# A change to a kernel

A Trainium2 kernel in raw Bass. Each change is traced through the code before it is run; then its result is given, and at the end why.

## The inputs

The reference program's inputs, by name, type and shape:

~~~text
L0_attn_x: float32 [4, 1024, 128]
L0_attn_ln_gamma: float32 [128]
L0_attn_ln_beta: float32 [128]
L0_attn_w_qkv: float32 [128, 384]
L0_attn_b_qkv: float32 [384]
L0_attn_w_out: float32 [128, 128]
L0_attn_b_out: float32 [128]
L0_ffn_W_fc: float32 [512, 128]
L0_ffn_W_proj: float32 [128, 512]
L1_attn_Wq: float32 [128, 128]
L1_attn_bq: float32 [128]
L1_attn_Wk: float32 [128, 128]
L1_attn_bk: float32 [128]
L1_attn_Wv: float32 [128, 128]
L1_attn_bv: float32 [128]
L1_attn_Wo: float32 [128, 128]
L1_attn_bo: float32 [128]
L1_ffn_cn_w1: float32 [128, 128]
L1_ffn_cn_b1: float32 [128]
L1_ffn_cn_w2: float32 [128, 64]
L1_ffn_cn_b2: float32 [64]
L1_ffn_cn_w3: float32 [64, 32]
L1_ffn_cn_b3: float32 [32]
L1_ffn_cn_w4: float32 [32, 1]
L1_ffn_cn_b4: float32 [1]
L1_ffn_gc_w1: float32 [128, 64]
L1_ffn_gc_b1: float32 [64]
L1_ffn_gc_w2: float32 [64, 32]
L1_ffn_gc_b2: float32 [32]
L1_ffn_gc_w3: float32 [32, 1]
L1_ffn_gc_b3: float32 [1]
L1_ffn_adaptive_range: float32 [1]
~~~

## The kernel

This version passes the check below. Parts that the changes do not touch are left out, as marked.

~~~python
from contextlib import ExitStack
import numpy as np
import concourse.bass as bass
from concourse import mybir
F32 = mybir.dt.float32
# ... lines 6 to 11 stand in the diff
P = 128
B, T, C = 4, 1024, 128
H, D = 16, 8
N = B * T
NT = N // P
BT = T // P
HALF = 512
HT = HALF // P
G = 4
# ... lines 21 to 41 left out
    "b3": [P, 1], "g1": [C, H1], "g2": [H1, H2], "g3": [H2, 1], "gb1": [H1, 1], "gb2": [H2, 1],
    "scalars": [P, 3],
}
# ... lines 45 to 67 stand in the diff
def after_first(eng, count, body):
    body(0)
# ... lines 70 to 81 left out
        ins = nc.tensor.matmul(out[c:c + COLUMN, :], weight[:, c:c + COLUMN], rows, start=start, stop=stop, tile_position=(0, c))
    return ins
class Chain:
    def __init__(self, eng, sem, base=0):
        self.eng, self.sem, self.base, self.n = eng, sem, base, 0
    def mark(self, ins):
        self.n += 1
        ins.then_inc(self.sem, 1)
    def wait(self):
        self.eng.wait_ge(self.sem, self.base + self.n)
    def after(self, ins):
        self.mark(ins)
        self.wait()
# ... lines 95 to 101 left out
RING = 4
CUT = HALF // 2
SLOTS = 3
PER = BT * NG * 2
W9 = D + 1
WX = 3 * W9
KN = 32
# ... lines 109 to 111 left out
def build(nc, a):
    x_t = a["L0_attn_x"].rearrange("b (t p) c -> p (b t) c", p=P)
    out_t = a["out"].rearrange("b (t p) c -> p (b t) c", p=P)
    with ExitStack() as ctx:
        def sb(name, shape, dt=F32):
            return ctx.enter_context(nc.sbuf_tensor(name, shape, dt))
# ... lines 118 to 137 left out
        for name in ("x_first", "x_second", "x_rest", "cn_zeroed", "cn_in", "zeroed", "made", "stored00", "stored01", "stored02",
                     "stored03", "stored10", "stored11", "wo_in", "w1_in", "ext_kept"):
            s[name] = ctx.enter_context(nc.semaphore(name))
        s["staged"] = [[ctx.enter_context(nc.semaphore(f"staged{n}{gp}")) for gp in range(2)] for n in range(2)]
        with ExitStack() as ctx0:
            def sb0(name, shape, dt=F32):
                return ctx0.enter_context(nc.sbuf_tensor(name, shape, dt))
# ... lines 145 to 212 left out
def v_columns(v_ps, vt, bv, hf, s2):
    def by_head(ap):
        return ap.rearrange("p t (g s j d) -> p (t g) s j d", g=2, s=2, j=G)[:, :, s2, :, :]
    at = 2 * W9 * s2
    return (vt[:, HT * hf:HT * hf + HT, :, :, at:at + D].rearrange("p t g j d -> p (t g) j d"),
            by_head(v_ps[:, :].rearrange("p (t c) -> p t c", c=C)), by_head(bv[:, :, :]))
def spread(pool, s, b):
    for s2 in range(2):
        by_head = s["xn"][:, BT * b:BT * b + BT, :].rearrange("p t (g s j d) -> p (t g) s j d", g=2, s=2, j=G)[:, :, s2, :, :]
        at = 2 * W9 * s2
        ins = pool.tensor_copy(s["vt"][b % 2][:, :, :, :, at:at + D].rearrange("p t g j d -> p (t g) j d"), by_head)
    return ins
def prologue(nc, a, s, x_t):
    M = 2 * B
    with ExitStack() as ctx:
        def sb(name, shape, dt=F32):
# ... lines 229 to 235 stand in the diff
        fc, proj = sb("fc", [P, FC, C]), sb("proj", [P, FF])
        ext_bf = [sb(f"ext_bf{side}", [3 * H, T], BF16) for side in range(2)]
# ... lines 238 to 244 left out
        parts, ext = s["early"] + s["parts"], s["ext"]
# ... lines 246 to 259 left out
        with nc.Block() as block:
            @block.sync
            def _(sp):
# ... lines 263 to 290 left out
                for m in range(M - 2):
# ... lines 292 to 297 left out
                    if m == 3:
                        sp.wait_ge(ext_rdy, 1)
                        sp.dma_start(s["q_ext"][1].rearrange("r (b t) -> r b t", b=B),
                                     ext[0][0:3 * H, :].rearrange("r (o t) -> r o t", o=1).broadcast_to([3 * H, B, T])).then_inc(s["ext_kept"], 16)
                        sp.wait_ge(ext_rdy, 2)
                        sp.dma_start(s["k_ext"], ext[1][0:3 * H, :]).then_inc(s["ext_kept"], 16)
            @block.gpsimd
            def _(pool):
                constants_on_pool(nc, pool, s)
                pool.memset(s["head_of"][:, :], 0.0).then_inc(headed, 1)
                pool.wait_ge(headed, 1)
                for d in range(D):
                    pool.affine_select(out=s["head_of"][:, 0:H], in_=s["head_of"][:, 0:H], compare_op=ALU.not_equal, fill=1.0,
                                       base=-d, pattern=[[-D, H]], channel_multiplier=1).then_inc(headed, 1)
                    pool.wait_ge(headed, d + 2)
                pool.memset(s["cn"]["w3"][:, :], 0.0).then_inc(s["cn_zeroed"], 1)
                for n in range(2):
                    for s2 in range(2):
                        at = 2 * W9 * s2 + D
                        ins = pool.memset(s["vt"][n][:, :, :, :, at:at + 1], 1.0)
                ins.then_inc(v_preset, 1)
                pool.wait_ge(ext_in, 32)
                for z in range(2):
                    pool.tensor_copy(ext[z][0:3 * H, :], ext_bf[z][:, :]).then_inc(ext_rdy, 1)
                pool.wait_ge(rooted, 1)
                for m in range(6, M):
                    for t in range(HT):
                        n = HT * m + t
                        ins = pool.tensor_scalar(hs[:, n, :], s["x"][:, n, :], s["mean"][:, n:n + 1], rstd[:, 0, n:n + 1],
                                                 ALU.subtract, ALU.mult)
                    ins.then_inc(hs_late, 1)
            @block.scalar
            def _(act):
# ... lines 331 to 374 left out
            def _(dve):
# ... lines 376 to 402 left out
                def low_of(m, z):
                    hf = m % 2
                    dve.wait_ge(squared, 2 * m + z + 1)
                    nc.vector.scalar_tensor_tensor(parts[m % 4][:, z, 1, :], pq[hf][z][:, :], b_col[:, z:z + 1],
                                                   parts[m % 4][:, z, 0, :].bitcast(F32), ALU.add, ALU.subtract).then_inc(lo_rdy, 1)
                def peak_of(b):
                    dve.wait_ge(norm_ps, 2 * b + 2)
                    nc.vector.reduce_max(norms[:, b:b + 1], pn[:, :], axis=AX.X).then_inc(norm_in, 1)
# ... lines 411 to 414 left out
                for k in range(ROOT_STEPS):
                    root(0, BT, k)
                    ch.wait()
# ... lines 418 to 430 left out
                for k in range(ROOT_STEPS):
                    root(BT, FIRST, k)
                    spread_of(FIRST + k, FIRST + k + 1)
                    ch.wait()
# ... lines 435 to 443 left out
                for k in range(ROOT_STEPS):
                    root(FIRST, NT, k)
                    if k == 2:
                        dve.wait_ge(bv_in, 16)
# ... lines 448 to 453 stand in the diff
                ratios()
                normalized(5)
                for m in range(2, M):
# ... lines 457 to 463 stand in the diff
                        dve.wait_ge(misc_ps, 4 + hf)
                        if hf == 0:
                            dve.wait_ge(v_zero, 1)
                            dve.wait_ge(v_preset, 1)
                        for s2 in range(2):
                            dst, src, add = v_columns(misc, s["vt"][0], s["bv0"], hf, s2)
                            ins = nc.vector.tensor_tensor(dst, src, add, ALU.add)
# ... lines 471 to 482 left out
            def _(pe):
# ... lines 484 to 493 left out
                def norms_of(m):
# ... lines 495 to 498 left out
                    for z in range(2):
                        at = 2 * KN * hf + KN * z
# ... lines 501 to 537 left out
                            n = HT * (m - 5) + t
                            ins = nc.tensor.matmul(misc[:, t * C:(t + 1) * C], s["y"][:, n, :], w0[:, 2, :], start=True, stop=True)
                        ins.then_inc(misc_ps, 1)
# ... lines 541 to 547 stand in the diff
        def sb(name, shape, dt=F32):
            return ctx.enter_context(nc.sbuf_tensor(f"m{layer}_{name}", shape, dt))
        sem = Semaphores(nc, s["ctx"], f"m{layer}_")
# ... lines 551 to 561 left out
        copied, scored, limited, reduced, base_in, split, turned, row_in, out, again, early = (sem(x) for x in (
            "copied", "scored", "limited", "reduced", "base_in", "split", "turned", "row_in", "out", "again", "early"))
        def unit(b, gp, gs, qt):
            return b * (NG * BT) + gs * BT + qt + 2 * BT * gp
        with nc.Block() as block:
            @block.sync
            def _(sp):
                with sp.If(sp.value_load(s["flag"][0:1, 0:1], min_val=0, max_val=1) > 0):
                    sp.dma_start(base[:, :, :], a["q_shift"][layer]).then_inc(base_in, 16)
                    if layer == 0:
                        keep_last(sp, s, [early, early])
                        sp.wait_ge(early, 64)
                    for n in range(2 * (2 - layer)):
                        sp.wait_ge(s[f"stored{layer}{n}"], 32 * B if layer else 32 * (2 - n // 2))
                    for gp in range(1 + layer):
                        sp.wait_ge(s["staged"][layer][gp], 16 * LOADS)
                    with sp.Fori(0, B) as b:
                        for gp in range(2):
                            sp.wait_ge(used[gp], START + b)
                            load_pair(sp, s, layer, b, gp, staged[gp])
                    sp.wait_ge(row_in, START + NT)
                    sp.dma_start(s["q_ext"][layer], rows[:, :]).then_inc(out, 16)
                    sp.wait_ge(out, 16)
                    for gp in range(2):
                        load_pair(sp, s, layer, 0, gp, again)
                    sp.wait_ge(again, 2 * 16 * LOADS)
                with sp.Else():
                    sp.nop()
            @block.tensor
            def _(pe):
                with pe.If(pe.value_load(s["flag"][0:1, 0:1], min_val=0, max_val=1) > 0):
                    with pe.Fori(0, B) as b:
                        for gp in range(2):
                            with pe.Fori(0, 2) as gs:
                                with pe.Fori(0, BT) as qt:
                                    pe.wait_ge(copied, unit(b, gp, gs, qt) + 1)
                                    for i in range(G):
                                        part = slice(STACK * i, STACK * i + STACK)
                                        for k0 in range(0, T, HALF):
                                            ins = nc.tensor.matmul(sc[i][:, k0:k0 + HALF], q_now[part, :], k_now[part, k0:k0 + HALF],
                                                                   start=True, stop=True)
                                    ins.then_inc(scored, 1)
                    with pe.Fori(0, NT) as t:
                        pe.wait_ge(split, 6)
                        pe.wait_ge(row_in, START + t)
                        nc.tensor.transpose(sc[0][:, 0:P // 2].bitcast(BF16),
                                            parts[:, bass.ds(t, 1), :, :].rearrange("p o r h -> p (o r h)"),
                                            s["ident_bf"][:, :]).then_inc(turned, 1)
                with pe.Else():
                    pe.nop()
            @block.vector
            def _(dve):
                with dve.If(dve.value_load(s["flag"][0:1, 0:1], min_val=0, max_val=1) > 0):
# ... lines 615 to 623 left out
                    with dve.Fori(0, B) as b:
                        for gp in range(2):
                            with dve.Fori(0, 2) as gs:
                                with dve.Fori(0, BT) as qt:
# ... lines 628 to 630 left out
                                    group = bass.ds(gs + 2 * gp, 1)
                                    nc.vector.tensor_copy(q_now[:, :], q_st[:, group, bass.ds(qt * P, P)].rearrange("p o t -> p (o t)"))
                                    nc.vector.tensor_copy(k_now[:, :], k_st[:, group, :].rearrange("p o t -> p (o t)")).then_inc(copied, 1)
                                    dve.wait_ge(scored, now + 1)
                                    for i in range(G):
                                        source = sc[i]
                                        if causal:
# ... lines 638 to 640 left out
                                            nc.vector.tensor_tensor(masked[:, :], sc[i][:, :], allowed[:, bass.ds(qt * -P + (T - P), T)],
                                                                    ALU.add).then_inc(limited, 1)
# ... lines 643 to 670 left out
    work.update(stats=sb("stats", [P, HT, 6]), moments=sb("moments", [P, HT, 2]))
    return work
def half_norm_op(nc, chain, s, work, first, k):
# ... lines 674 to 677 left out
    chain.wait()
# ... lines 679 to 682 left out
        ins = nc.vector.tensor_scalar_add(work["var"][:, :], moments[:, :, 1], EPS)
    else:
        ins = root_step(nc, k - HT - 2, *(work[x][:, :] for x in ("var", "fix", "root", "rstd")))
# ... lines 686 to 688 left out
        ins = nc.vector.tensor_scalar(s["xs1"][:, HT * hf + n, :], s["x"][:, first + n, :], work["moments"][:, n, 0:1],
                                      work["rstd"][:, n:n + 1], ALU.subtract, ALU.mult)
# ... lines 691 to 731 left out
def first_attention(nc, a, s):
    S = B * PER
    ENDS = 2 * 2
    STEP_END = PER // ENDS
# ... lines 736 to 738 left out
        return next(n for n, one in enumerate(fills) if one[0:3] == (kind, b, hf))
    def pieces_at(pair):
        return [(n, kind, b, hf, pairs.index(pair), len(pairs)) for n, (kind, b, hf, pairs) in enumerate(fills)
                if pair in pairs]
    def place(t):
        b, r = divmod(t, PER)
        gp, r = divmod(r, 2 * STEP_END)
        qh, r = divmod(r, STEP_END)
        gs, kt = divmod(r, BT)
        return b, gp, qh, gs, kt
# ... lines 749 to 755 stand in the diff
        hidden = [own[:, f, :] for f in range(FC)]
        on, xs1, norms = s["on"], s["xs1"], s["norms1"]
# ... lines 758 to 760 left out
        mem = [s["ext"][0][:, HALF * n:HALF * n + HALF].rearrange("p (t c) -> p t c", c=C) for n in range(2)]
        count = sb("count", [P, HT, C])
        th = [s["ext"][1][:, HALF * hf:HALF * hf + HALF].rearrange("p (t c) -> p t c", c=C) for hf in range(2)]
        square = [sb(f"square{hf}", [P, 2, HALF], BF16) for hf in range(2)]
        work = half_norm_tiles(sb)
        scores = [ctx.enter_context(nc.psum_tensor(f"a0_sc{n}", [P, 2, HALF], F32)) for n in range(SLOTS)]
        o_ps = ctx.enter_context(nc.psum_tensor("a0_o", [P, HALF], F32))
        side = ctx.enter_context(nc.psum_tensor("a0_side", [P, HALF], F32))
        side_tiles = side[:, :].rearrange("p (t c) -> p t c", c=C)
        staged = s["staged"][0]
        scored, expd, pv_done = sem("scored"), sem("expd"), sem("pv_done")
# ... lines 772 to 781 left out
        with nc.Block() as block:
            @block.sync
            def _(sp):
                def load(b, gp):
                    last = PER * (b - 1) + 2 * STEP_END * (gp + 1) - 1
                    sp.wait_ge(scored, 2 * last + 2)
# ... lines 788 to 797 left out
                for name, slots, wait in (("L0_attn_w_out", s["wo_x"], s["wo_in"]), ("L1_attn_Wo", s["wo_x1"], s["w1_in"])):
                    by_slot = a[name].rearrange("(u j d) c -> j u d c", u=4, j=G)
                    for j in range(G):
                        sp.dma_start(slots[32 * j:32 * j + 32, :], by_slot[j]).then_inc(wait, 16)
# ... lines 802 to 821 left out
            def _(act):
                for t in range(S):
                    b, gp, qh, gs, kt = place(t)
                    if t >= RING:
                        act.wait_ge(pv_done, t - RING + 1)
                    for pair in range(2):
                        unit = 2 * t + pair
                        act.wait_ge(scored, unit + 1)
                        nc.scalar.activation(probs[t % RING][:, 2 * pair:2 * pair + 2, :], scores[unit % SLOTS][:, :, :],
                                             ACT.Exp).then_inc(expd, 1)
                    for hf, at in ((0, 42), (1, 62)):
                        if t % PER == at:
                            act.wait_ge(spiked, SPIKE_OPS * (2 * b + hf + 1))
                            nc.scalar.activation(th[hf][:, :, :], s["y"][:, tiles(b, hf), :], ACT.Tanh,
                                                 scale=GATE_SCALE).then_inc(th_rdy, 1)
            @block.gpsimd
            def _(pool):
                def update(b, hf):
                    pool.wait_ge(side_in, fill_index("mix", b, hf) + 1)
                    pool.wait_ge(gated, 2 * b + hf + 1)
                    pool.tensor_tensor(mix[hf][:, :, :], mix[hf][:, :, :], s["y"][:, tiles(b, hf), :], ALU.mult).then_inc(scaled, 1)
                    pool.wait_ge(scaled, 2 * b + hf + 1)
                    x = s["x"][:, tiles(b, hf), :]
                    pool.tensor_tensor(x, x, mix[hf][:, :, :], ALU.add).then_inc(updated, 1)
                def skips(b):
                    for hf in range(2):
                        pool.wait_ge(xs0_rdy, 2 * b + hf + 1)
                        skip = s["xn"][:, tiles(b, hf), :]
                        pool.tensor_tensor(skip, skip, s["bo"][:, 0:1, :].broadcast_to([P, HT, C]), ALU.add).then_inc(skip_rdy, 1)
                def squares(b, hf):
                    for f in range(FC):
                        pool.wait_ge(side_in, fill_index("fc", b, (hf, f)) + 1)
                        pool.tensor_tensor(hidden[f], hidden[f], hidden[f], ALU.mult).then_inc(hid_rdy, 1)
                def norm_squares(b, hf):
                    for z in range(2):
                        pool.wait_ge(side_in, fill_index("qk"[z], b, hf) + 1)
                        if b > 0:
                            pool.wait_ge(side_in, fill_index("norm", b - 1, hf) + 1)
                        high = parts[hf][:, z, 0, :].bitcast(F32)
                        pool.tensor_tensor(square[hf][:, z, :], high, high, ALU.mult).then_inc(sq_rdy, 1)
                for b in range(B):
                    if b > 0:
                        update(b - 1, 1)
                        skips(b)
                    squares(b, 0)
                    if b == 0:
                        pool.wait_ge(scaled_w, 1)
                        skips(b)
                    squares(b, 1)
                    if b > 0:
                        norm_squares(b - 1, 0)
                    update(b, 0)
                    if b > 0:
                        norm_squares(b - 1, 1)
            @block.vector
            def _(dve):
                ends, spike, norm1 = Chain(dve, end_link), Chain(dve, spiked), Chain(dve, ln1)
                def end(e):
                    t = turn[e % 2]
                    gp, hf = divmod(e % ENDS, 2)
                    dve.wait_ge(pv_done, STEP_END * e + STEP_END)
                    if e == 0:
                        dve.wait_ge(s["stored01"], 64)
                    nc.vector.transpose(t[:, :], o_ps[:, :]).then_inc(o_free, 1)
                    dve.wait_ge(o_free, e + 1)
                    gather(nc, ends, t[:, :], recip[:, :, :], s["gathered"][hf][:, :, :, :, :], gp)
                    if gp == 1:
                        ends.wait()
# ... lines 890 to 913 left out
                def extra(b, r):
# ... lines 915 to 939 left out
                    for hf, at, own in ((1, 6, b - 1), (0, 29, b)):
                        if 0 <= own < B and not (own == B - 1 and hf == 1):
                            first = BT * own + HT * hf
# ... lines 943 to 947 left out
                            if r == at + 2:
                                norm1.wait()
                                normed_half(nc, s, work, first, hf).then_inc(xs1_rdy, 1)
                def evacuate(n, kind, b, hf):
# ... lines 952 to 956 left out
                    elif kind == "y":
                        for t in range(HT):
                            at = BT * b + HT * hf + t
                            ins = nc.vector.tensor_scalar(s["y"][:, at, :], side_tiles[:, t, :], s["rho"][:, at:at + 1], None, ALU.mult)
                    elif kind == "v0":
                        if b >= 2:
                            dve.wait_ge(pv_done, PER * (b - 1))
                        for s2 in range(2):
                            dst, src, add = v_columns(side, vt[b % 2], s["bv0"], hf, s2)
# ... lines 966 to 993 left out
                nc.vector.memset(o_ps[:, :], 0.0).then_inc(o_clear, 1)
# ... lines 995 to 1002 left out
            def _(pe):
                pe.wait_ge(o_clear, 1)
                def score(t):
                    b, gp, qh, gs, kt = place(t)
# ... lines 1007 to 1009 left out
                    for unit in (2 * t, 2 * t + 1):
                        if unit >= SLOTS:
                            pe.wait_ge(expd, unit - SLOTS + 1)
                    for i in range(G):
# ... lines 1014 to 1016 left out
                        if i % 2 == 1:
                            ins.then_inc(scored, 1)
                def product(t, c0, c1):
                    b, gp, qh, gs, kt = place(t)
                    opens, closes = gs == 0 and kt == 0, gs == 1 and kt == BT - 1
                    if c0 == 0:
                        pe.wait_ge(expd, 2 * t + 2)
# ... lines 1024 to 1030 left out
                    if c1 == HALF:
                        ins.then_inc(pv_done, 1)
# ... lines 1033 to 1066 left out
                for pair in range(LAST):
                    if 2 * pair < S:
                        score(2 * pair)
                    if 0 <= 2 * pair - 1 - LAG < S:
# ... lines 1071 to 1073 left out
                    if 2 * pair < S:
                        score(2 * pair + 1)
# ... lines 1076 to 1082 stand in the diff
        return a[name].rearrange("(c o) -> c o", o=1)
    loads = [(cn["g1"][:, :], a["L1_ffn_gc_w1"]), (cn["g2"][:, :], a["L1_ffn_gc_w2"]),
# ... lines 1085 to 1087 left out
    for n, name in enumerate(("L1_ffn_cn_b4", "L1_ffn_gc_b3", "L1_ffn_adaptive_range")):
        loads.append((cn["scalars"][:, n:n + 1], column(name).broadcast_to([P, 1])))
# ... lines 1090 to 1104 left out
SIDE_DVE = ("mix31", "q30", "k30", "v30", "n30", "q31", "k31", "v31", "n31")
def middle(nc, a, s):
# ... lines 1107 to 1113 stand in the diff
        w1, w2, w3, w4, b1, b2, b3, g1, g2, g3, gb1, gb2, scalars = (s["cn"][name] for name in (
            "w1", "w2", "w3", "w4", "b1", "b2", "b3", "g1", "g2", "g3", "gb1", "gb2", "scalars"))
# ... lines 1116 to 1164 left out
        with nc.Block() as block:
            @block.sync
            def _(sp):
                for e in range(3, 6):
                    own = slice(WAYS * e + EXTRA, P, STACK)
                    sp.dma_start(s["k_st"][own, :, :].bitcast(F32),
                                 s["k_ext"][H * (e - 3):H * (e - 2), :].rearrange("(g j) t -> j g t", g=NG)).then_inc(ext_in, 16)
                    sp.dma_start(s["q_st"][own, :, :].bitcast(F32), s["one_ext"].rearrange("(g j) t -> j g t", g=NG)).then_inc(ext_in, 16)
                for hf in range(2):
                    sp.wait_ge(stored[hf], 32 * (B - 1))
                for gp in range(2):
                    load_pair(sp, s, 1, 0, gp, s["staged"][1][gp])
                for hf in range(2):
                    for z in range(2):
                        sp.wait_ge(side_dve, dve_count(f"{'qk'[z]}3{hf}"))
                        rows = (s["q_hl"][1], s["k_hl"][1])[z]
                        tok = slice(T * OWN + HALF * hf, T * OWN + HALF * hf + HALF)
                        sp.dma_start(rows[:, :, tok], parts[hf][:, z, :, :].bitcast(F32)).then_inc(stored[hf], 16)
                sp.wait_ge(ext_in, 16 * 6)
            @block.gpsimd
            def _(pool):
                def squares(hf):
                    for z in range(2):
                        pool.wait_ge(side_act, act_count(f"{'qk'[z]}3{hf}"))
                        high = parts[hf][:, z, 0, :].bitcast(F32)
                        pool.tensor_tensor(square[hf][:, z, :], high, high, ALU.mult).then_inc(sq_rdy, 1)
                squares(0)
                pool.wait_ge(side_act, act_count("xt31"))
                pool.tensor_copy(xt31, half(OWN, 1)).then_inc(saved, 1)
                for b in range(2):
                    spread(pool, s, b)
                squares(1)
            @block.scalar
            def _(act):
# ... lines 1199 to 1274 left out
            def _(dve):
# ... lines 1276 to 1365 left out
            def _(pe):
# ... lines 1367 to 1387 left out
                def last_layer(n):
# ... lines 1389 to 1394 left out
                    for q in range(4):
                        rows = slice(H2 * q, H2 * q + H2)
                        ins = nc.tensor.matmul(ps[z][:, q, :], w4_all[rows, :], h3[rows, :], start=True, stop=True,
                                               tile_position=(H2 * q, 0))
# ... lines 1399 to 1478 left out
                last_layer(ROUNDS - 1)
                norms_of(1, pa[:, 3, :])
# ... lines 1481 to 1490 stand in the diff
        for qh in range(2):
            own = HT * qh
            def whole(gs):
                return [([(gs, kt, 0, 0, HALF)], ()) for kt in range(own)]
            def diagonal(gs):
                return [([(gs, own, 0, 0, HALF)], (0,)),
                        ([(gs, own + 1, P, 0, 3 * P), (gs, own + 3, 3 * P, 3 * P, P)], (0, 3))]
            shared = [([(gs, own + 2, 2 * P, 2 * P * gs, 2 * P) for gs in range(2)], (0, 2))]
# ... lines 1499 to 1514 left out
def second_attention(nc, a, s, out_t):
    plan = causal_steps()
    PER1 = len(plan)
    S = B * PER1
# ... lines 1519 to 1524 left out
    def fill_index(kind, b, hf):
        return next(n for n, one in enumerate(fills) if one[0:3] == (kind, b, hf))
    def pieces_at(pair):
        return [(n, kind, b, hf, pairs.index(pair), len(pairs)) for n, (kind, b, hf, pairs) in enumerate(fills)
                if pair in pairs]
    def masked_count(t):
        b, r = divmod(t, PER1)
        return b * sum(len(step[3]) > 0 for step in plan) + sum(len(step[3]) > 0 for step in plan[:r + 1])
# ... lines 1533 to 1545 stand in the diff
        side_tiles = side[:, :].rearrange("p (t c) -> p t c", c=C)
        tail_banks = [scores[t // 2][:, t % 2, 0:C] for t in range(HT)]
        staged = s["staged"][1]
        scored, expd, pv_done, masked = sem("scored"), sem("expd"), sem("pv_done"), sem("masked")
# ... lines 1550 to 1555 stand in the diff
        def tiles(b, hf):
            return slice(BT * b + HT * hf, BT * b + HT * hf + HT)
# ... lines 1558 to 1563 stand in the diff
                def load(b, gp):
                    last = PER1 * (b - 1) + PER1 // 2 * (gp + 1) - 1
                    sp.wait_ge(scored, 2 * last + 2)
                    load_pair(sp, s, 1, b, gp, staged[gp])
                def keep(b, hf):
                    sp.wait_ge(updated, 2 * b + hf + 1)
                    sp.dma_start(out_t[:, tiles(b, hf), :], s["x"][:, tiles(b, hf), :]).then_inc(kept[hf], 16)
                for hf in range(2):
                    sp.wait_ge(s[f"stored1{hf}"], 32 * B)
                for b in range(B):
                    if b + 1 < B:
                        load(b + 1, 0)
                    if b > 0:
                        keep(b - 1, 1)
                    if b + 1 < B:
                        load(b + 1, 1)
                    keep(b, 0)
                for k in range(2):
                    sp.wait_ge(tailed[k], 1)
                    sp.dma_start(out_t[:, tail_tiles(k), :], s["x"][:, tail_tiles(k), :]).then_inc(kept[k], 16)
                sp.wait_ge(kept[0], 16 * (B + 1))
                sp.wait_ge(kept[1], 16 * B)
            @block.scalar
            def _(act):
                for t in range(S):
                    b, r = divmod(t, PER1)
                    if t >= RING:
                        act.wait_ge(pv_done, t - RING + 1)
# ... lines 1592 to 1599 stand in the diff
                            if b > 0:
                                act.wait_ge(gated, 2 * (b - 1) + hf + 1)
                            nc.scalar.activation(th[hf][:, :, :], s["y"][:, tiles(b, hf), :], ACT.Tanh, scale=0.5).then_inc(th_rdy, 1)
            @block.gpsimd
            def _(pool):
                def update(b, hf):
                    pool.wait_ge(side_in, fill_index("mix", b, hf) + 1)
                    pool.wait_ge(gated, 2 * b + hf + 1)
                    pool.tensor_tensor(mix[hf][:, :, :], mix[hf][:, :, :], s["y"][:, tiles(b, hf), :], ALU.mult).then_inc(scaled, 1)
                    pool.wait_ge(scaled, 2 * b + hf + 1)
                    x = s["x"][:, tiles(b, hf), :]
                    pool.tensor_tensor(x, x, mix[hf][:, :, :], ALU.add).then_inc(updated, 1)
                def mask(t):
                    columns = plan[t % PER1][3]
                    if not columns:
                        return
                    pool.wait_ge(expd, 2 * t + 2)
# ... lines 1617 to 1621 left out
                for t in range(S):
# ... lines 1623 to 1626 left out
                    if 0 < b < B - 1 and r == 5:
                        pool.wait_ge(pv_done, PER1 * b)
                        spread(pool, s, b + 1).then_inc(v_rdy, 1)
                    if b == B - 1 and r == 24:
                        pool.wait_ge(gated, 2 * B)
                        pool.tensor_tensor(mix[1][:, :, :], s["y"][:, tiles(b, 1), :], s["bo"][:, 1:2, :].broadcast_to([P, HT, C]),
                                           ALU.mult).then_inc(lifted, 1)
                        pool.wait_ge(lifted, 1)
                        x = s["x"][:, tiles(b, 1), :]
                        pool.tensor_tensor(x, x, mix[1][:, :, :], ALU.add).then_inc(lifted, 1)
# ... lines 1637 to 1640 left out
                pool.tensor_tensor(x, x, mix[1][:, 0:2, :], ALU.add).then_inc(tailed[0], 1)
            @block.vector
            def _(dve):
                ends = Chain(dve, end_link)
                def lift(e):
                    b, k = divmod(e, ENDS)
                    dve.wait_ge(pv_done, PER1 * b + closing[k] + 1)
                    nc.vector.transpose(turn[e % 2][:, :], o_ps[:, :]).then_inc(o_free, 1)
                def settle(e):
# ... lines 1650 to 1653 left out
                    if gp == 1:
                        ends.wait()
                        nc.vector.transpose(on[hf][:, :], s["gathered"][hf][:, :, :, :, :].rearrange("p n g s d -> p (n g s d)")).then_inc(on_rdy, 1)
                def gate(b, hf):
                    y = s["y"][:, tiles(b, hf), :]
                    dve.wait_ge(th_rdy, 2 * b + hf + 1)
                    nc.vector.scalar_tensor_tensor(y, th[hf][:, :, :], 1.0, y, ALU.add, ALU.mult).then_inc(gated, 1)
                def evacuate(n, kind, b, hf):
# ... lines 1662 to 1664 left out
                    elif kind == "mix":
                        if b > 0:
                            dve.wait_ge(updated, 2 * (b - 1) + hf + 1)
                        nc.vector.tensor_tensor(mix[hf][:, :, :], side_tiles, s["bo"][:, 1:2, :].broadcast_to([P, HT, C]),
                                                ALU.add).then_inc(side_in, 1)
                def settle_last(k):
# ... lines 1671 to 1673 left out
                    last = s["gathered"][1][:, blocks, :, :, :]
                    ends.after(nc.vector.transpose(t, o_ps[:, cols]))
                    gather(nc, ends, t, recip[:, blocks, :], last, 1)
                    ends.wait()
                    nc.vector.transpose(on[1][:, cols], last.rearrange("p n g s d -> p (n g s d)")).then_inc(tail_on, 1)
                def gain(k):
                    dve.wait_ge(tail_ps, k + 1)
                    if k == 0:
# ... lines 1682 to 1687 stand in the diff
                    b, r = divmod(pair, PER1 // 2)
# ... lines 1689 to 1694 stand in the diff
                    if ending:
                        settle(e)
                        e += 1
# ... lines 1698 to 1703 stand in the diff
                gain(0)
                gain(1)
                dve.wait_ge(gained, 2)
                x = s["x"][:, tail_tiles(1), :]
                nc.vector.tensor_tensor(x, x, mix[1][:, 2:4, :], ALU.add).then_inc(tailed[1], 1)
            @block.tensor
            def _(pe):
                pe.wait_ge(o_clear, 1)
                def score(t):
                    b, r = divmod(t, PER1)
                    gp, qh, pieces, columns, opens, _ = plan[r]
                    steep = gp == 0 and len(columns) > 0 and pieces[0][0] == 0
# ... lines 1716 to 1724 stand in the diff
                            capped = i < STEEP and steep and gs == 0
                            ins = nc.tensor.matmul(banks[i][:, at:at + w], k_st[part, 2 * gp + gs, kt * P:(kt + 1) * P],
                                                   q_st[part, 2 * gp + gs, qh * HALF + q0:qh * HALF + q0 + w], start=True, stop=not capped)
                            if i % 2 == 1 and n == len(pieces) - 1 and not (steep and gs == 0):
                                ins.then_inc(scored, 1)
                        if steep and gs == 0:
                            for i in range(STEEP):
                                ins = nc.tensor.matmul(banks[i][:, columns[n] * P:columns[n] * P + CORNER], s["ident_bf"][:, :],
                                                       s["mask_kq"][:, 0:CORNER], start=False, stop=True)
                            if n == len(pieces) - 1:
                                ins.then_inc(scored, 2)
                def shares(t):
                    _, _, pieces, _, opens, _ = plan[t % PER1]
# ... lines 1738 to 1743 left out
                    gs, kt, _, _, _ = pieces[0]
                    return [(gs, kt, 0, 0, CUT)], [(gs, kt, CUT, CUT, HALF - CUT)]
                def product(t, share):
                    b, r = divmod(t, PER1)
                    gp, qh, _, columns, opens, closes = plan[r]
                    pieces = shares(t)[share]
                    first, last = share == 0 or not shares(t)[0], share == 1 or not shares(t)[1]
                    if not pieces:
                        return
                    if first:
                        if columns:
                            pe.wait_ge(masked, masked_count(t))
                        else:
                            pe.wait_ge(expd, 2 * t + 2)
                        if opens and t > 0:
                            pe.wait_ge(o_free, ENDS * b + closing.index(next(c for c in closing if c >= r)))
# ... lines 1760 to 1771 stand in the diff
                    if kind == "z":
                        for t in range(HT):
# ... lines 1774 to 1780 left out
                for pair in range(LAST):
                    if 2 * pair < S:
                        score(2 * pair)
                    if 0 <= 2 * pair - 1 - LAG1 < S:
# ... lines 1785 to 1787 left out
                    if 2 * pair < S:
                        score(2 * pair + 1)
# ... lines 1790 to 1801 stand in the diff
        "L1_ffn_cn_b2", "L1_ffn_cn_w3", "L1_ffn_cn_b3", "L1_ffn_cn_w4", "L1_ffn_cn_b4", "L1_ffn_gc_w1", "L1_ffn_gc_b1",
        "L1_ffn_gc_w2", "L1_ffn_gc_b2", "L1_ffn_gc_w3", "L1_ffn_gc_b3", "L1_ffn_adaptive_range"]
def position_rows():
    slopes = 2.0 ** (-8.0 * (np.arange(H) + 1) / H)
    shift = (slopes.astype(np.float32)[:, None] * (T - 1 - np.arange(T, dtype=np.float32))).astype(np.float32)
    q = np.zeros((2, ROWS - SPLIT_ROWS, H, T), np.uint16)
    k = np.zeros((2, ROWS - SPLIT_ROWS, H, T), np.uint16)
# ... lines 1809 to 1830 left out
~~~

## The check

Each version is built for the chip and then run in the instruction-level simulator with its race detector on. The run must end, and the outputs must be finite and agree with the reference within bounds. A version can fail by a data race, a semaphore race, a deadlock, NaN or inf, wrong values, a read of memory that it has not written, or a refusal by the build. The simulator fills memory that was never written with NaN and refuses most reads of bytes that still belong to an earlier tile.

## Change 1, to the kernel above

~~~diff
--- before.py
+++ after.py
@@ -6,6 +6,7 @@
 F32R = mybir.dt.float32r
 BF16 = mybir.dt.bfloat16
 I32 = mybir.dt.int32
+U32 = mybir.dt.uint32
 ALU = mybir.AluOpType
 ACT = mybir.ActivationFunctionType
 AX = mybir.AxisListType
@@ -45,23 +46,13 @@
 COUPLING_LOADS = 23
 class Semaphores:
     def __init__(self, nc, ctx, prefix):
-        self.nc, self.ctx, self.prefix, self.all = nc, ctx, prefix, []
+        self.nc, self.ctx, self.prefix = nc, ctx, prefix
     def __call__(self, name):
-        self.all.append(self.ctx.enter_context(self.nc.semaphore(f"{self.prefix}{name}")))
-        return self.all[-1]
+        return self.ctx.enter_context(self.nc.semaphore(f"{self.prefix}{name}"))
     def pair(self, name):
         return self.many(name, 2)
     def many(self, name, n):
         return [self(f"{name}{k}") for k in range(n)]
-    def wiped(self):
-        ids = sorted(h.num for h in self.all)
-        firsts = [n for n in ids if n - 1 not in ids]
-        with self.nc.Block() as block:
-            @block.sync
-            def _(sp):
-                for n in firsts:
-                    end = next(m for m in range(n, n + len(ids) + 1) if m not in ids)
-                    sp.sem_clear(range(n, end))
 def reached(eng, sem, count):
     if not (isinstance(count, int) and count <= 0):
         eng.wait_ge(sem, count)
@@ -229,7 +220,7 @@
             return ctx.enter_context(nc.sbuf_tensor(f"p_{name}", shape, dt))
         def ps(name):
             return ctx.enter_context(nc.psum_tensor(f"p_{name}", [P, HALF], F32))
-        sem = Semaphores(nc, ctx, "p_")
+        sem = Semaphores(nc, s["ctx"], "p_")
         w_raw = sb("w_raw", [P, 3, C])
         norm_col = sb("norm_col", [P, 2])
         beta = sb("beta", [P, P])
@@ -448,6 +439,8 @@
                         nc.vector.tensor_tensor(s["bv0"][:, :, :], s["bv0"][:, :, :],
                                                 misc[:, C:2 * C].rearrange("p (o c) -> p o c", o=1).broadcast_to([P, HT, C]),
                                                 ALU.add).then_inc(misc_in, 1)
+                    if k == 0:
+                        peak_of(0)
                     if k in (5, 8):
                         low_of(2, k // 8)
                     ch.wait()
@@ -457,7 +450,7 @@
                     if m > 2:
                         low_of(m, 0)
                         low_of(m, 1)
-                    if m % 2 == 0:
+                    if m % 2 == 0 and m > 2:
                         peak_of(m // 2 - 1)
                     if m in (5, 6):
                         hf = m - 5
@@ -541,7 +534,6 @@
                 norms_of(M - 1)
                 pe.wait_ge(tail, 1)
                 nc.tensor.matmul(tr[0][0:1, 0:P], top[:, :], s["ident"][:, :], start=True, stop=True).then_inc(peak_turned, 1)
-        sem.wiped()
 def row_maxima(nc, a, s, layer):
     causal = layer == 1
     with ExitStack() as ctx:
@@ -749,7 +741,7 @@
     with ExitStack() as ctx:
         def sb(name, shape, dt=F32):
             return ctx.enter_context(nc.sbuf_tensor(f"a0_{name}", shape, dt))
-        sem = Semaphores(nc, ctx, "a0_")
+        sem = Semaphores(nc, s["ctx"], "a0_")
         q_st, k_st, vt, parts = s["q_st"], s["k_st"], s["vt"], s["parts"]
         probs = [sb(f"probs{n}", [P, G, HALF]) for n in range(RING)]
         own, late = (t[:, :, :, :].bitcast(F32).rearrange("p z n t -> p (z n) t") for t in s["early"])
@@ -1076,7 +1068,6 @@
                     if 0 <= 2 * pair - LAG < S:
                         product(2 * pair - LAG, 0, HALF)
                         product(2 * pair + 1 - LAG, 0, CUT)
-        sem.wiped()
 def load_coupling_weights(sp, a, s):
     cn = s["cn"]
     def column(name):
@@ -1107,7 +1098,7 @@
     with ExitStack() as ctx:
         def sb(name, shape, dt=F32):
             return ctx.enter_context(nc.sbuf_tensor(f"n_{name}", shape, dt))
-        sem = Semaphores(nc, ctx, "n_")
+        sem = Semaphores(nc, s["ctx"], "n_")
         ROUNDS = STREAMS * CYCLES
         OWN = B - 1
         Q = P // 4
@@ -1481,10 +1472,20 @@
                 pe.wait_ge(peaks, 1)
                 nc.tensor.matmul(pa[0:1, 3, 0:2 * KN], top[:, :], s["ident"][0:2 * KN, 0:2 * KN], start=True,
                                  stop=True).then_inc(peak_turned, 1)
-        sem.wiped()
 LAG1 = 2
 CORNER = 96
 STEEP = 1
+GROUP_STEPS = 18
+TAKES = {6: 2, 7: 3, 8: 0, 14: 1}
+POWER_SETS = ((0, 2), (2, 4))
+POWER_AT = ((5, 5, 5, 6, 6, 7), (8, 8, 8, 9, 9, 9))
+HELD_OUT = (8, 9)
+FRACTION, EXPONENT, ONE = 0x007FFFFF, 0x7F800000, 0x3F800000
+BITS_PER_E = float(np.float32(2.0 ** 23 / np.log(2.0)))
+BITS_OF_ONE = float(np.float32((127.0 - 6.2072499967381) * 2.0 ** 23))
+LEADING = 2.0 ** (BITS_OF_ONE / 2.0 ** 23 - 127.0)
+QUARTIC = [float(np.float32(c / LEADING)) for c in (-0.0021252070, 0.16661338, 0.31201603, 0.50996422)]
+POWER_OPS = 6
 def causal_steps():
     steps = []
     for gp in range(2):
@@ -1533,13 +1534,15 @@
     with ExitStack() as ctx:
         def sb(name, shape, dt=F32):
             return ctx.enter_context(nc.sbuf_tensor(f"a1_{name}", shape, dt))
-        sem = Semaphores(nc, ctx, "a1_")
+        sem = Semaphores(nc, s["ctx"], "a1_")
         q_st, k_st, vt, on = s["q_st"], s["k_st"], s["vt"], s["on"]
         probs = [sb(f"probs{n}", [P, G, HALF]) for n in range(RING)]
         turn = [sb(f"turn{n}", [P, HALF]) for n in range(2)]
         recip = sb("recip", [P, HALF // 32, 2])
         mix = [sb(f"mix{hf}", [P, HT, C]) for hf in range(2)]
         th = [sb(f"th{hf}", [P, HT, C]) for hf in range(2)]
+        held, bits = (t[:, :, :, :].bitcast(F32).rearrange("p z n t -> p (z n t)") for t in s["early"])
+        fraction = s["ext"][0]
         scores = [ctx.enter_context(nc.psum_tensor(f"a1_sc{n}", [P, 2, HALF], F32)) for n in range(SLOTS)]
         o_ps = ctx.enter_context(nc.psum_tensor("a1_o", [P, HALF], F32))
         side = ctx.enter_context(nc.psum_tensor("a1_side", [P, HALF], F32))
@@ -1550,6 +1553,7 @@
         o_clear, o_free, end_link, on_rdy = sem("o_clear"), sem("o_free"), sem("end_link"), sem("on_rdy")
         side_ps, side_in, th_rdy, gated = sem("side_ps"), sem("side_in"), sem("th_rdy"), sem("gated")
         v_rdy, scaled, updated, lifted = (sem(x) for x in ("v_rdy", "scaled", "updated", "lifted"))
+        taken, powered = sem("taken"), sem("powered")
         tail_on, tail_ps, gained = (sem(x) for x in ("tail_on", "tail_ps", "gained"))
         tailed = sem.pair("tailed")
         kept = sem.many("kept", 2)
@@ -1558,6 +1562,11 @@
         def tail_tiles(k):
             first = BT * (B - 1) + HT + 2 * k
             return slice(first, first + 2)
+        def kept_heads(t):
+            return [h for h in range(G) if TAKES.get(t % GROUP_STEPS) != h]
+        def taken_count(t):
+            g, r = divmod(t, GROUP_STEPS)
+            return g * len(TAKES) + sum(at <= r for at in TAKES)
         with nc.Block() as block:
             @block.sync
             def _(sp):
@@ -1592,8 +1601,9 @@
                     for pair in range(2):
                         unit = 2 * t + pair
                         act.wait_ge(scored, unit + 1)
-                        nc.scalar.activation(probs[t % RING][:, 2 * pair:2 * pair + 2, :],
-                                             scores[unit % SLOTS][:, :, :], ACT.Exp).then_inc(expd, 1)
+                        heads = [h for h in kept_heads(t) if h // 2 == pair]
+                        nc.scalar.activation(probs[t % RING][:, heads[0]:heads[-1] + 1, :],
+                                             scores[unit % SLOTS][:, heads[0] % 2:heads[-1] % 2 + 1, :], ACT.Exp).then_inc(expd, 1)
                     for hf in range(2):
                         if r == TANH_AT[hf]:
                             act.wait_ge(side_in, fill_index("z", b, hf) + 1)
@@ -1682,6 +1692,33 @@
                         dve.wait_ge(lifted, 2)
                     banks = scores[k][:, :, 0:C]
                     nc.vector.tensor_tensor(mix[1][:, 2 * k:2 * k + 2, :], banks, s["y"][:, tail_tiles(k), :], ALU.mult).then_inc(gained, 1)
+                power = Chain(dve, powered)
+                def take(t):
+                    h = TAKES.get(t % GROUP_STEPS)
+                    if h is None or t >= S:
+                        return
+                    unit = 2 * t + h // 2
+                    at = HALF * list(TAKES).index(t % GROUP_STEPS)
+                    dve.wait_ge(scored, unit + 1)
+                    nc.vector.tensor_scalar(bits[:, at:at + HALF].bitcast(U32), scores[unit % SLOTS][:, h % 2, :],
+                                            BITS_PER_E, BITS_OF_ONE, ALU.mult, ALU.add).then_inc(taken, 1)
+                def power_op(g, j, k):
+                    first, last = (HALF * n for n in POWER_SETS[j])
+                    y, out, m = bits[:, first:last], held[:, first:last], fraction[:, 0:last - first]
+                    if k == 0:
+                        dve.wait_ge(taken, len(TAKES) * g + POWER_SETS[j][1])
+                        if g > 0:
+                            dve.wait_ge(pv_done, GROUP_STEPS * g)
+                        ins = nc.vector.tensor_scalar(m.bitcast(U32), y.bitcast(U32), FRACTION, ONE, ALU.bitwise_and, ALU.bitwise_or)
+                    elif k == 1:
+                        ins = nc.vector.tensor_scalar(y.bitcast(U32), y.bitcast(U32), EXPONENT, None, ALU.bitwise_and)
+                    elif k < POWER_OPS - 1:
+                        power.wait()
+                        ins = nc.vector.scalar_tensor_tensor(out, m if k == 2 else out, QUARTIC[k - 2], m, ALU.add, ALU.mult)
+                    else:
+                        power.wait()
+                        ins = nc.vector.scalar_tensor_tensor(out, out, QUARTIC[k - 2], y, ALU.add, ALU.mult)
+                    power.mark(ins)
                 nc.vector.memset(o_ps[:, :], 0.0).then_inc(o_clear, 1)
                 e = 0
                 for pair in range(LAST):
@@ -1689,6 +1726,7 @@
                     ending = e < B * ENDS - 1 and 2 * pair - LAG1 > PER1 * (e // ENDS) + closing[e % ENDS]
                     if ending:
                         lift(e)
+                    take(2 * pair)
                     for n, kind, at, hf, piece, pieces in pieces_at(pair):
                         if piece == pieces - 1:
                             evacuate(n, kind, at, hf)
@@ -1698,6 +1736,14 @@
                     for hf in range(2):
                         if b < B and r == GATE_AT[hf]:
                             gate(b, hf)
+                    take(2 * pair + 1)
+                    group, place = divmod(pair, GROUP_STEPS // 2)
+                    for j in range(2):
+                        for k in range(POWER_OPS):
+                            if POWER_AT[j][k] == place and group < 2 * B:
+                                power_op(group, j, k)
+                            elif POWER_AT[j][k] == place + GROUP_STEPS // 2 and group > 0:
+                                power_op(group - 1, j, k)
                 dve.wait_ge(pv_done, S)
                 settle_last(0)
                 settle_last(1)
@@ -1716,9 +1762,12 @@
                     banks = [scores[(2 * t + i // 2) % SLOTS][:, i % 2, :] for i in range(G)]
                     if opens and qh == 0:
                         pe.wait_ge(staged[gp], 16 * LOADS * (b + 1))
-                    for unit in (2 * t, 2 * t + 1):
-                        if unit >= SLOTS:
-                            pe.wait_ge(expd, unit - SLOTS + 1)
+                    for unit in (2 * t - SLOTS, 2 * t + 1 - SLOTS):
+                        if unit >= 0:
+                            pe.wait_ge(expd, unit + 1)
+                            h = TAKES.get(unit // 2 % GROUP_STEPS)
+                            if h is not None and h // 2 == unit % 2:
+                                pe.wait_ge(taken, taken_count(unit // 2))
                     for n, (gs, kt, q0, at, w) in enumerate(pieces):
                         for i in range(G):
                             part = slice(STACK * i, STACK * i + STACK)
@@ -1760,12 +1809,21 @@
                         if b > 1 and r == 0:
                             pe.wait_ge(v_rdy, b - 1)
                     for n, (gs, kt, q0, at, w) in enumerate(pieces):
-                        for h in range(G):
+                        for h in kept_heads(t):
                             ins = nc.tensor.matmul(o_ps[32 * h:32 * h + 2 * W9, q0:q0 + w],
                                                    vt[b % 2][:, kt, gp, h, W9 * gs:W9 * gs + 2 * W9], probs[t % RING][:, h, at:at + w],
                                                    start=opens, stop=closes and last and n == len(pieces) - 1, tile_position=(0, 32 * h))
                     if last:
                         ins.then_inc(pv_done, 1)
+                def held_product(g, j):
+                    b, gp = divmod(g, 2)
+                    pe.wait_ge(powered, POWER_OPS * (2 * g + j + 1))
+                    for n in range(*POWER_SETS[j]):
+                        r = list(TAKES)[n]
+                        h, (gs, kt, _, _, _) = TAKES[r], plan[GROUP_STEPS * gp + r][2][0]
+                        nc.tensor.matmul(o_ps[32 * h:32 * h + 2 * W9, :],
+                                         vt[b % 2][:, kt, gp, h, W9 * gs:W9 * gs + 2 * W9], held[:, HALF * n:HALF * n + HALF],
+                                         start=False, stop=False, tile_position=(0, 32 * h))
                 def piece_of(n, kind, b, hf, piece, pieces):
                     if piece == 0:
                         pe.wait_ge(side_in, n)
@@ -1790,12 +1848,15 @@
                     if 0 <= 2 * pair - LAG1 < S:
                         product(2 * pair - LAG1, 0)
                         product(2 * pair + 1 - LAG1, 0)
+                    for j in range(2):
+                        group, place = divmod(pair - HELD_OUT[j], GROUP_STEPS // 2)
+                        if place == 0 and 0 <= group < 2 * B:
+                            held_product(group, j)
                 for k in range(2):
                     pe.wait_ge(tail_on, k + 1)
                     for t in (2 * k, 2 * k + 1):
                         ins = nc.tensor.matmul(tail_banks[t], on[1][:, t * P:(t + 1) * P], s["wo_x1"][:, :], start=True, stop=True)
                     ins.then_inc(tail_ps, 1)
-        sem.wiped()
 _INS = ["L0_attn_x", "L0_attn_ln_gamma", "L0_attn_ln_beta", "L0_attn_w_qkv", "L0_attn_b_qkv", "L0_attn_w_out",
         "L0_attn_b_out", "L0_ffn_W_fc", "L0_ffn_W_proj", "L1_attn_Wq", "L1_attn_bq", "L1_attn_Wk", "L1_attn_bk",
         "L1_attn_Wv", "L1_attn_bv", "L1_attn_Wo", "L1_attn_bo", "L1_ffn_cn_w1", "L1_ffn_cn_b1", "L1_ffn_cn_w2",
~~~

### Trace

1. Hunks in order.
 - `U32` is added.
 - `Semaphores` loses `all` and `wiped()`. Five regions allocate from `s["ctx"]`, and the four `sem.wiped()` calls go.
 - Prologue: `peak_of(0)` moves from trip m=2 into the third root loop at k==0 (`norm_ps`, `pn`, `norms[:, 0:1]`, `norm_in`).
 - New constants `GROUP_STEPS`, `TAKES`, `POWER_*`, `HELD_OUT` and polynomial numbers.
 - `second_attention` gains `held`, `bits` (over `s["early"]`), `fraction` (`s["ext"][0]`), and semaphores `taken`, `powered`.
 - ACT exponentiates only `kept_heads`.
 - DVE gains `take` and `power_op`.
 - PE `score` also waits on `taken`, `product` skips taken heads, and `held_product` adds into `o_ps`.

2. Semaphores. Does dropping the clear leave a wait that an old count meets? Each region's handles now stay allocated in `s["ctx"]` under distinct prefixes, so no later region receives a used number. `row_maxima` already allocates from `s["ctx"]`, so the key exists. The core has 256 semaphores, of which some are reserved. The printed lists suggest under that in total, though the full count is left out. No reuse, hence no clear is needed.

3. `peak_of(0)`. It waits for `norm_ps` 2, so PE must finish `norms_of(0)` and `norms_of(1)` without DVE work that follows k==0 of the last root loop. In that same loop `low_of(2, 0)` at k=5 already waits for `squared` 5, so the four earlier squares exist without the later normalizations. PE's exact placement of `norms_of(1)` is left out. The first two half-batches normalize before this loop, and nothing printed closes a cycle. The m>2 guard keeps one call per b: m=4 gives 1, m=6 gives 2. The count holds.

4. Plan indices. For qh=0: two diagonal steps for each gs plus one shared, 5 steps. For qh=1: 4+2 for each gs plus one shared, 13. That makes 18 per gp, equal to `GROUP_STEPS`, and PER1=36, S=144, 8 groups = 2*B. Taken in order, 5 to 8 are whole(0), 9 and 10 diagonal, 11 shared, 12 and 13 diagonal, 14 to 17 whole(1). Steps 6, 7, 8, 14 are then whole: one piece, 512 columns, no mask. The ordering lines are left out, but the printed counts fit.

5. ACT slices. At r=6, h=2: pair 0 gives heads 0..1; pair 1 gives [3], so `probs[..., 3:4]` from scores index 1. At r=8, h=0: pair 0 gives [1]. `expd` still rises twice per step. The missing head in `probs` is never read, because `product` loops over the same `kept_heads(t)`, and whole steps have no mask work.

6. Score banks. `scores[n]` is [P, 2, 512] fp32, two 2 KiB banks. DVE reads bank h%2 while ACT reads the other, so there is no bank collision. For reuse, PE waits `expd >= unit+1`, and if the unit held a taken head, `taken_count`. Step 6 of group 0: count 1, head 2, pair 1, unit 13, reused by unit 16. Step 14: count 4, unit 28. Step 140: 7*4+4=32, unit 280. Each matches the DVE order of takes. Reuse is ordered.

7. Sizes. `s["early"]` viewed as F32 must hold 4*512=2048 per partition. The parts layout is two z, two halves, 512 words, which gives 2048. `fraction` uses up to 1024 columns, and `ext[0]` has T=1024 across P rows as first attention uses it. Are they still allocated and unused here? Their allocation lines are left out; the earlier regions' blocks have ended, and nothing printed in this region touches them.

8. Arithmetic. bits = x*2^23/ln2 + (127-6.207)*2^23, converted to uint32. The mantissa m lies in [1,2), the polynomial at m=1 is 0.01353-0.00213+0.16661+0.31202+0.50996=1.0000, and at m=2 about 2.0. Dividing by `LEADING` undoes the 6.207 shift, so the product with the exponent word is exp(x). Does a deeply negative score break it? Below about -84 the value is negative. The result depends on the conversion to uint32; saturation gives zero, a correct vanishing probability. The Trainium skill does not say how the conversion treats negatives. This stays a modest risk.

9. Legality. `take` reads one PSUM operand and writes SBUF on VectorE. `power_op` bit operations pair AND with OR on U32 in and out; the Trainium skill's page on DVE scalar operands says bit mode is exact on the 32-bit lane with raw immediates. The `scalar_tensor_tensor` inputs all start at partition 0.

10. DVE hazards. k=2 onward waits on `power` before reading m, y or `out`, which covers read-after-write. k=1 rewrites y just after k=0 reads it. That is a same-engine write after read with no wait between the two; k=1 itself reads exactly y and overwrites it in place. `fraction` is rewritten by the j=1 set at place 8, after k=5 of j=0 waited for k=4, its last reader. The next group's take of slot 2 (pair 9g+13) follows k=5 of the old j=1 (pair 9g+9): its `scored` comes from PE after `held_product(g, 1)` waited for `powered` 12g+12. Ordered.

11. `held_product` placement. `product` at pair p handles steps 2p-2 and 2p-1, the odd one's second share a pair later. Held sets run at pairs 9g+8 and 9g+9, after opening step 18g+5 with its `start`. Does set 1 run before closing step 17 signals `pv_done`? At pair 9g+9 share 0 of step 17 precedes it. The `shares` lines are partly left out, yet the printed last ones split a single piece at `CUT`, so step 17, as a whole step, plausibly has work in share 1, at pair 9g+10. `lift` begins at 2p-2>18g+17, p=9g+10, and waits for that `pv_done`. Then the write precedes the signal. The same signal guards rewriting `held` (`pv_done >= 18g`) and `spread`. If step 17 were wholly in share 0, a race would follow; no printed line shows that.

12. Deadlock. PE blocks at pair 9g+8 on powered 12g+6, made by DVE through place 7, which needs scores up to step 15 only. At pair 9g+9 it needs 12g+12; DVE's ops there wait on its own `power` count, behind the takes to step 14. The last group: place 9 falls at pair 72, within `LAST` since product 143 is issued there. No cycle appears.

13. Weighing. The riskiest new access is `held_product(g, 1)` into `o_ps` against `lift`; it closes if step 17 signals `pv_done` from share 1, as the printed `first` and `last` logic suggests. Lesser doubts are the negative conversion and the life of `early`. Nothing printed fails on every schedule, so the forecast is a pass.

Verdict before the run: it passes the check (chance of passing: 70 in 100).

### Result

The version passed the check. It also gave the right result on a Trainium2 chip.

## Why change 1 passed

A near version failed with a data race:

~~~text
PsumBankConflict: PSUM bank conflict (core 0): Activation READ(a1_sc0) and the earlier DVE READ(a1_sc0) both use PSUM bank 0, partitions 0-31, and nothing orders them: the earlier instruction is DVE instruction #777 and engine Activation is only synchronized with DVE instructions through #776.
[cut]
~~~

From that version to this one (the hunks that bear on the fault; 2 others are left out):

~~~diff
--- before.py
+++ after.py
@@ -1477,8 +1477,7 @@
 STEEP = 1
 GROUP_STEPS = 18
-TAKEN = HALF // 2
-TAKES = {6: 0, 7: 1, 8: 2, 9: 3, 12: 1, 14: 3}
-POWER_SETS = ((0, 4), (4, 6))
-POWER_AT = ((5, 5, 5, 6, 6, 7), (8, 8, 8, 8, 9, 9))
+TAKES = {6: 2, 7: 3, 8: 0, 14: 1}
+POWER_SETS = ((0, 2), (2, 4))
+POWER_AT = ((5, 5, 5, 6, 6, 7), (8, 8, 8, 9, 9, 9))
 HELD_OUT = (8, 9)
 FRACTION, EXPONENT, ONE = 0x007FFFFF, 0x7F800000, 0x3F800000
@@ -1564,10 +1563,6 @@
             first = BT * (B - 1) + HT + 2 * k
             return slice(first, first + 2)
-        def taken_columns(h):
-            return slice(0, TAKEN) if h % 2 == 0 else slice(HALF - TAKEN, HALF)
-        def kept_columns(t, h):
-            if TAKES.get(t % GROUP_STEPS) != h:
-                return 0, HALF
-            return (TAKEN, HALF) if h % 2 == 0 else (0, HALF - TAKEN)
+        def kept_heads(t):
+            return [h for h in range(G) if TAKES.get(t % GROUP_STEPS) != h]
         def taken_count(t):
             g, r = divmod(t, GROUP_STEPS)
@@ -1607,8 +1602,7 @@
                         unit = 2 * t + pair
                         act.wait_ge(scored, unit + 1)
-                        columns = slice(kept_columns(t, 2 * pair)[0], HALF + kept_columns(t, 2 * pair + 1)[1])
-                        nc.scalar.activation(probs[t % RING][:, 2 * pair:2 * pair + 2, :].rearrange("p n t -> p (n t)")[:, columns],
-                                             scores[unit % SLOTS][:, :, :].rearrange("p n t -> p (n t)")[:, columns],
-                                             ACT.Exp).then_inc(expd, 1)
+                        heads = [h for h in kept_heads(t) if h // 2 == pair]
+                        nc.scalar.activation(probs[t % RING][:, heads[0]:heads[-1] + 1, :],
+                                             scores[unit % SLOTS][:, heads[0] % 2:heads[-1] % 2 + 1, :], ACT.Exp).then_inc(expd, 1)
                     for hf in range(2):
                         if r == TANH_AT[hf]:
@@ -1705,10 +1699,10 @@
                         return
                     unit = 2 * t + h // 2
-                    at = TAKEN * list(TAKES).index(t % GROUP_STEPS)
+                    at = HALF * list(TAKES).index(t % GROUP_STEPS)
                     dve.wait_ge(scored, unit + 1)
-                    nc.vector.tensor_scalar(bits[:, at:at + TAKEN].bitcast(U32), scores[unit % SLOTS][:, h % 2, taken_columns(h)],
+                    nc.vector.tensor_scalar(bits[:, at:at + HALF].bitcast(U32), scores[unit % SLOTS][:, h % 2, :],
                                             BITS_PER_E, BITS_OF_ONE, ALU.mult, ALU.add).then_inc(taken, 1)
                 def power_op(g, j, k):
-                    first, last = (TAKEN * n for n in POWER_SETS[j])
+                    first, last = (HALF * n for n in POWER_SETS[j])
                     y, out, m = bits[:, first:last], held[:, first:last], fraction[:, 0:last - first]
                     if k == 0:
~~~

The riskiest place is the score tile that ScalarE and VectorE now both read, with nothing ordering the two. In this version a step's taken head is a whole 512-column fp32 bank of `scores[unit % SLOTS]`. ScalarE reads `heads[0] % 2:heads[-1] % 2 + 1`, which for a taken unit is the other bank alone, and `take` reads `[:, h % 2, :]`. At step 6, unit 13, head 2: VectorE reads bank 0 of slot 1 and ScalarE bank 1.

The near version split one head's bank by columns: `take` read 256 columns through `taken_columns(h)`, and ScalarE read the remaining 256 plus the other head. Both touched one bank with no wait between them. The message reports that on `a1_sc0`, bank 0, partitions 0-31, as two reads. The pair is likely a `take` and an `ACT.Exp` of one unit; the message names engines and tile, not lines.

The deciding rule is the PSUM page's: two engines on one bank and quadrant collide, reads against reads and disjoint columns included. Message and page agree.

PE's later overwrite is kept off both readers by `pe.wait_ge(expd, unit + 1)` and `pe.wait_ge(taken, taken_count(unit // 2))`. Accumulation into `o_ps` stays ahead of its reader through `powered` and `pv_done`.

The trace in hindsight. Step 6 decided it: separate banks for the two readers, then `expd` and `taken` before reuse. Step 11 is right that share 0 of step 17 comes before `held_product(g, 1)` in pair 9g+9: the printed calls put share 0 of step 18g+16 there (2p-2 = 18g+16), and step 18g+17's share 0 through `2 * pair + 1 - LAG1`. Step 17's pieces per share come from left-out lines, and the step says that it infers them. Steps 3, 4 and 7 also rest on left-out lines. The pass, on simulator and chip, settles the uint32 conversion doubt in step 8 for the tested inputs only; whether they hold a score below about -84 is not printed. No numeric value in the other steps recounts differently.

To carry over. When work on a PSUM tile is divided between ScalarE and VectorE with no wait between them, check that the division falls on bank boundaries (or quadrants), since disjoint columns of one bank still collide even for two reads.
